# A change to a kernel

A Trainium2 kernel in Tile for eight cores. Each change is traced through the code before it is run; then its result is given, and at the end why.

## The inputs

From the reference program:

~~~python
kernel_name = 'mk_recurrent_d1_jaxref_r8_108117'
~~~

The reference program's inputs, by name, type and shape, before any split over the cores:

~~~text
L0_attn_x: bfloat16 [8, 512, 128]
L0_attn_Wq: bfloat16 [128, 128]
L0_attn_bq: bfloat16 [128]
L0_attn_Wdown: bfloat16 [128, 32]
L0_attn_bdown: bfloat16 [32]
L0_attn_Wup: bfloat16 [32, 256]
L0_attn_bup: bfloat16 [256]
L0_attn_Wout: bfloat16 [128, 128]
L0_attn_bout: bfloat16 [128]
L0_ffn_ln1_weight: bfloat16 [128]
L0_ffn_ln1_bias: bfloat16 [128]
L0_ffn_ln2_weight: bfloat16 [128]
L0_ffn_ln2_bias: bfloat16 [128]
L0_ffn_qkv_weight: bfloat16 [192, 128]
L0_ffn_proj_weight: bfloat16 [128, 128]
L0_ffn_router_weight: bfloat16 [128, 8]
L0_ffn_moe_w1: bfloat16 [8, 128, 256]
L0_ffn_moe_w2: bfloat16 [8, 256, 128]
~~~

## The kernel

This version passes the check below.

~~~python
import numpy as np
import ml_dtypes
from concourse import bass, mybir
from concourse import libnrt
BF = mybir.dt.bfloat16
F32 = mybir.dt.float32
HF = mybir.dt.float16
ACT = mybir.ActivationFunctionType
ALU = mybir.AluOpType
AX = mybir.AxisListType
EPS = 1e-05
CAP = 1280.0
NEG = -1.0e30
def input_shard_spec():
    return {"L0_attn_x": (None, ("core_a", "core_b", "hbm"), None)}
def _constants():
    p = np.arange(128)
    ident = np.eye(128, dtype=np.float32)
    same = p[:, None] // 32 == p[None, :] // 32
    strict = (same & (p[:, None] < p[None, :])).astype(np.float32)
    incl = (same & (p[:, None] <= p[None, :])).astype(np.float32)
    ind = np.zeros((128, 2, 8), np.float32)
    for sh in range(2):
        for s4 in range(4):
            ind[s4 * 32 : (s4 + 1) * 32, sh, sh * 4 + s4] = 1.0
    lo = np.zeros((4, 4, 8), np.float32)
    hi = np.zeros((4, 8, 8), np.float32)
    for s in range(4):
        lo[s, s + 1 :, :] = NEG
        hi[s, s + 5 :, :] = NEG
    mask = np.broadcast_to(np.concatenate([lo.reshape(-1), hi.reshape(-1)]), (128, 384))
    packed = np.concatenate([ident, strict, incl, ind.reshape(128, 16), mask], axis=1)
    pre = np.zeros((8, 64, 2, 128), np.float32)
    for c in range(8):
        for c2 in range(8):
            for s2 in range(8):
                for s in range(8):
                    if s2 < s or (s2 == s and c2 < c):
                        pre[c, c2 * 8 + s2, s // 4, (s % 4) * 32 : (s % 4 + 1) * 32] = 1.0
    return packed.astype(ml_dtypes.bfloat16), pre.reshape(8, 64, 256).astype(ml_dtypes.bfloat16)
def _routes(arm):
    rank = arm.logical % 8
    base = arm.logical - rank
    phys = [libnrt.logical_to_physical_core_id(base + r) for r in range(8)]
    masks = {r: libnrt.get_dma_mask_from_physical(phys[r], phys[0]) for r in range(1, 8)}
    return rank, libnrt.PhysicalAddress.from_phys(phys[0]), masks
def kernel(tc, ins, outs):
    nc = tc.nc
    out = outs[0]
    I = {k.replace("L0_", ""): v for k, v in ins.items()}
    packed_np, pre_np = _constants()
    packed_d = nc.inline_tensor(packed_np, name="packed_consts")
    pre_d = nc.inline_tensor(pre_np, name="prefix_masks")
    groups = [list(range(8))]
    isq = float(1.0 / np.sqrt(8.0))
    with (
        tc.sbuf_pool(name="sb", bufs=1) as sb,
        tc.psum_pool(name="psh", bufs=1) as psh,
        tc.psum_pool(name="psa", bufs=3) as psa,
        tc.psum_pool(name="psb", bufs=3) as psb,
    ):
        written_order = tc.manual_schedule(
            engines={mybir.EngineType.PE, mybir.EngineType.Activation, mybir.EngineType.DVE})
        written_order.__enter__()
        def T(shape, dt, name):
            return sb.tile(shape, dt, name=name)
        def A(shape, dt=F32):
            return psa.tile(shape, dt, tag="a", name="a")
        def B(shape, dt=F32):
            return psb.tile(shape, dt, tag="b", name="b")
        x = T([128, 4, 128], BF, "x")
        nc.sync.dma_start(
            out=x[:].rearrange("p (sh c) h -> p sh (c h)", sh=2),
            in_=I["attn_x"][:, :, :].rearrange("(sh s) (bh bl) h -> (s bh) sh (bl h)", sh=2, bl=2))
        cst = T([128, 784], BF, "cst")
        nc.scalar.dma_start(out=cst[:], in_=packed_d[:, :])
        ident = cst[:, 0:128]
        strict = cst[:, 128:256]
        incl = cst[:, 256:384]
        ind = cst[:, 384:400].rearrange("p (i s) -> p i s", i=2)
        mask_lo = cst[:, 400:528]
        mask_hi = cst[:, 528:784]
        wqkv = T([96, 2, 128], BF, "wqkv")
        nc.sync.dma_start(out=wqkv[:], in_=I["ffn_qkv_weight"][:, :].rearrange("(a o) h -> o a h", a=2))
        lnv = T([128, 4], BF, "lnv")
        for k, n in enumerate(["ffn_ln1_weight", "ffn_ln1_bias"]):
            nc.gpsimd.dma_start(out=lnv[:, k : k + 1], in_=I[n][:].unsqueeze(1))
        wdown = T([128, 32], BF, "wdown")
        nc.sync.dma_start(out=wdown[:], in_=I["attn_Wdown"][:, :])
        bdown = T([128, 1], BF, "bdown")
        nc.vector.memset(bdown[:], 1.0)
        nc.gpsimd.dma_start(out=bdown[0:32, :], in_=I["attn_bdown"][:].unsqueeze(1))
        wup = T([128, 256], BF, "wup")
        nc.gpsimd.memset(wup[:], 0.0)
        nc.sync.dma_start(out=wup[0:32, :], in_=I["attn_Wup"][:, :])
        nc.sync.dma_start(out=wup[32:33, :], in_=I["attn_bup"][:].unsqueeze(0))
        wq = T([128, 128], BF, "wq")
        nc.sync.dma_start(out=wq[:], in_=I["attn_Wq"][:, :])
        brow = T([128, 512], BF, "brow")
        nc.gpsimd.memset(brow[:], 0.0)
        nc.sync.dma_start(out=brow[0:1, 0:128], in_=I["attn_bq"][:].unsqueeze(0))
        wproj = T([128, 128], BF, "wproj")
        nc.sync.dma_start(out=wproj[:], in_=I["ffn_proj_weight"][:, :])
        for k, n in enumerate(["ffn_ln2_weight", "ffn_ln2_bias"]):
            nc.gpsimd.dma_start(out=lnv[:, k + 2 : k + 3], in_=I[n][:].unsqueeze(1))
        wr = T([128, 8], BF, "wr")
        nc.gpsimd.dma_start(out=wr[:], in_=I["ffn_router_weight"][:, :])
        w1 = T([128, 8, 256], BF, "w1")
        nc.sync.dma_start(out=w1[:], in_=I["ffn_moe_w1"][:, :, :].rearrange("e h f -> h e f"))
        pre = T([64, 2, 128], BF, "pre")
        pid = nc.gpsimd.partition_id()
        nc.gpsimd.dma_start(
            out=pre[:], in_=pre_d[bass.ds(pid, 1), :, :].rearrange("a k (i t) -> (a k) i t", i=2))
        w2 = T([128, 8, 2, 128], BF, "w2")
        nc.sync.dma_start(out=w2[:], in_=I["ffn_moe_w2"][:, :, :].rearrange("e (f a) h -> f e a h", a=2))
        wout = T([128, 128], BF, "wout")
        nc.sync.dma_start(out=wout[:], in_=I["attn_Wout"][:, :])
        bout = T([128, 128], BF, "bout")
        nc.sync.dma_start(out=bout[:], in_=I["attn_bout"][:].unsqueeze(0).to_broadcast([128, 128]))
        V, S, P, G = nc.vector, nc.scalar, nc.tensor, nc.gpsimd
        S.preload_act_table_set("natural_log_exp_and_others")
        wdT = T([128, 128], BF, "wdT")
        V.memset(wdT[:], 0.0)
        fill = T([128, 512], BF, "fill")
        V.memset(fill[:], 0.0)
        ones = T([128, 128], BF, "ones")
        V.memset(ones[:], 0.0)
        V.memset(ones[0:1, :], 1.0)
        eps1 = T([128, 2], F32, "eps1")
        V.memset(eps1[:, 0:1], EPS * EPS)
        V.memset(eps1[:, 1:2], EPS)
        iota8 = T([128, 4, 2, 8], F32, "iota8")
        G.iota(iota8[:], pattern=[[0, 8], [1, 8]], base=0, channel_multiplier=0, allow_small_or_imprecise_dtypes=True)
        idh = T([128, 128], HF, "idh")
        def warm(n, cols=512):
            warm_ps = B([128, cols])
            for _ in range(n):
                P.matmul(warm_ps[:], fill[:, 0:128], fill[:, 0:cols], start=True, stop=True)
        def mm(o, lhsT, rhs, start, stop):
            return P.matmul(o, lhsT, rhs, start=start, stop=stop, skip_group_check=True)
        def stats(src, n, name):
            st = T([128, n, 6], F32, name + "_st")
            mv = T([128, n, 2], F32, name + "_mv")
            for i in range(n):
                V.bn_stats(st[:, i, :], src[:, i, :])
            for i in range(n):
                V.bn_aggr(mv[:, i, :], st[:, i, :])
            return mv
        warm(7)
        S.copy(idh[:], ident)
        mv = stats(x, 4, "ln1")
        lv = T([128, 2, 4], F32, "lv")
        rs = T([128, 2, 4], F32, "rs")
        S.activation(lv[:, 0, :], mv[:, :, 1], ACT.Ln, bias=eps1[:, 0:1], scale=1.0 + EPS)
        S.activation(rs[:, 0, :], lv[:, 0, :], ACT.Exp, scale=-0.5)
        S.activation(lv[:, 1, :], mv[:, :, 1], ACT.Ln, bias=eps1[:, 1:2])
        S.activation(rs[:, 1, :], lv[:, 1, :], ACT.Exp, scale=-0.5)
        wt = T([128, 2, 192], BF, "wt")
        wtp = [A([128, 96], BF) for hh in range(2)]
        tv = [wtp[hh][:].rearrange("p (g c) -> p g c", g=2) for hh in range(2)]
        for hh in range(2):
            P.transpose(wtp[hh][:], wqkv[:, hh, :], ident[0:96, 0:96])
            S.copy(wt[:, hh, 0:64].rearrange("p (g c) -> p g c", g=2), tv[hh][:, :, 0:32])
            S.copy(wt[:, hh, 64:128].rearrange("p (g q d) -> p g q d", g=2, q=4),
                   tv[hh][:, :, 32:40].unsqueeze(2).to_broadcast([128, 2, 4, 8]))
        tpd = B([32, 128], BF)
        P.transpose(tpd[:], wdown[:], ident)
        S.copy(wdT[0:32, :], tpd[:])
        warm(1)
        wpn = T([128, 2, 128], BF, "wpn")
        for j in range(2):
            G.tensor_copy(wpn[:, :, j * 64 : (j + 1) * 64].rearrange("p a (d c) -> p a d c", d=8),
                          wproj[:].rearrange("p (a c d) -> p a d c", a=2, c=8))
        wp = T([128, 2, 2, 128], BF, "wp")
        G.memset(wp[:], 0.0)
        lnf = T([128, 4], F32, "lnf")
        xn = T([128, 4, 128], HF, "xn")
        xm = T([128, 4, 128], HF, "xm")
        lnT = T([128, 512], HF, "lnT")
        qk2 = T([128, 8, 128], HF, "qk2")
        v2 = T([128, 8, 8, 8], HF, "v2")
        def qk_heads(sh):
            pq = A([128, 4, 128])
            for s in range(4):
                for hh in range(2):
                    mm(pq[hh * 64 : (hh + 1) * 64, s, :], lnT[:, (sh * 4 + s) * 64 : (sh * 4 + s + 1) * 64],
                       wt[:, hh, 0:128], True, True)
            S.copy(qk2[:, sh * 4 : sh * 4 + 4, :], pq[:])
        wkv = T([128, 256], BF, "wkv")
        xnT = T([128, 512], BF, "xnT")
        for sh in range(2):
            tp = (A, B)[sh]([128, 256], HF)
            for bl in range(2):
                i = 2 * sh + bl
                V.tensor_scalar(xm[:, i, :], x[:, i, :], mv[:, i, 0:1], rs[:, 0, i : i + 1],
                                op0=ALU.subtract, op1=ALU.mult)
                P.transpose(tp[:].rearrange("h (s bl bh) -> h bl s bh", s=4, bl=2)[:, bl], xm[:, i, :], idh[:])
            if sh == 0:
                V.tensor_copy(lnf[:, 0:2], lnv[:, 0:2])
            S.activation(lnT[:, sh * 256 : (sh + 1) * 256], tp[:], ACT.Identity, bias=lnf[:, 1:2], scale=lnf[:, 0:1])
        for i in range(4):
            V.tensor_scalar(xn[:, i, :], x[:, i, :], mv[:, i, 0:1], rs[:, 1, i : i + 1],
                            op0=ALU.subtract, op1=ALU.mult)
        G.tensor_copy(lnf[:, 2:4], lnv[:, 2:4])
        pw = B([128, 2, 256])
        mm(pw[:, 0], wdT[:], wup[:], True, True)
        mm(pw[:, 1], bdown[:].to_broadcast([128, 128]), wup[:], True, True)
        def kv_weights(lo):
            for c, p, dst in ((0, 128, wkv[:, 0:256]), (1, 1, brow[0:1, 256:512])):
                pwv = pw[0:p, c].rearrange("p (g c) -> p g c", c=16)
                if lo:
                    S.copy(dst[:, 0:128].rearrange("p (g d) -> p g d", d=8), pwv[:, :, 0:8])
                else:
                    S.copy(dst[:, 128:256].rearrange("p (d g) -> p d g", d=8),
                           pwv[:, :, 8:16].rearrange("p g d -> p d g"))
        kv_weights(True)
        qk_heads(0)
        for hh in range(2):
            V.tensor_copy(wt[:, hh, 128:192].rearrange("p (d g q) -> p d g q", d=8, g=2),
                          tv[hh][:, :, 40:48].rearrange("p g d -> p d g").unsqueeze(3).to_broadcast([128, 8, 2, 4]))
        tp = B([128, 512], HF)
        for i in range(4):
            P.transpose(tp[:, i * 128 : (i + 1) * 128], xn[:, i, :], idh[:])
        V.tensor_copy(xnT[:], tp[:])
        qk_heads(1)
        def v_heads():
            pq = A([128, 8, 64])
            for s in range(8):
                for hh in range(2):
                    mm(pq[hh * 64 : (hh + 1) * 64, s, :], lnT[:, s * 64 : (s + 1) * 64], wt[:, hh, 128:192], True, True)
            S.copy(v2[:].rearrange("p t d h -> p t (d h)"), pq[:])
        st = {}
        def products(sh):
            nt, mask = ((4, mask_lo), (8, mask_hi))[sh]
            pr = T([128, 4, nt, 64], HF, f"pr2_{sh}")
            V.tensor_tensor(
                pr[:], qk2[:, sh * 4 : sh * 4 + 4, 0:64].unsqueeze(2).to_broadcast([128, 4, nt, 64]),
                qk2[:, 0:nt, 64:128].unsqueeze(1).to_broadcast([128, 4, nt, 64]), op=ALU.mult)
            st[sh] = (nt, mask, pr)
        def pair_scores(sh):
            nt, mask, pr = st[sh]
            sc = A([128, 4, nt, 8])
            scf = sc[:].rearrange("p s t h -> p (s t h)")
            mm(scf, ident, mask, True, False)
            for d in range(8):
                mm(scf, idh[:], pr[:].rearrange("p s t (h d) -> p (s t h) d", d=8)[:, :, d], False, d == 7)
            st[sh] = (nt, sc)
        def softmax(sh):
            nt, sc = st[sh]
            nm = T([128, 4, 8], BF, f"nm2_{sh}")
            V.tensor_reduce(nm[:], sc[:].rearrange("p s t h -> p s h t"), axis=AX.X, op=ALU.max, negate=True)
            mm(sc[:], ident, nm[:].unsqueeze(2).to_broadcast([128, 4, nt, 8]), False, True)
            e2 = T([128, 4, nt, 8], HF, f"e2_{sh}")
            S.activation(e2[:].rearrange("p s t h -> p (s t h)"), sc[:].rearrange("p s t h -> p (s t h)"),
                         ACT.Exp, scale=isq)
            st[sh] = (nt, e2)
        def denominator(sh):
            nt, e2 = st[sh]
            ao = A([128, 5, 64])
            zp = ao[:, 4, 0:32].rearrange("p (s h) -> p s h", h=8)
            for t in range(nt):
                mm(zp, idh[:], e2[:, :, t, :], t == 0, t == nt - 1)
            rz = T([128, 4, 8], F32, f"rz2_{sh}")
            S.activation(rz[:], zp, ACT.Ln)
            S.activation(rz[:], rz[:], ACT.Exp, scale=-1.0)
            st[sh] = (nt, e2, ao, rz)
        def values(sh, t0, t1):
            nt, e2, ao, rz = st[sh]
            for t in range(t0, t1):
                s0 = max(t - 4 * sh, 0)
                pv = T([128, 4 - s0, 8, 8], HF, f"pv{sh}_{t}")
                V.tensor_tensor(
                    pv[:], e2[:, s0:4, t, :].unsqueeze(2).to_broadcast([128, 4 - s0, 8, 8]),
                    v2[:, t].unsqueeze(1).to_broadcast([128, 4 - s0, 8, 8]), op=ALU.mult)
                mm(ao[:, s0:4, :], idh[:], pv[:].rearrange("p s d h -> p s (d h)"), t == 0, t == nt - 1)
        h1 = [psh.tile([128, 2, 128], F32, name=f"h1_{k}") for k in range(2)]
        xl = T([128, 4, 128], HF, "xl")
        l2T = T([128, 512], HF, "l2T")
        def project(sh):
            nt, e2, ao, rz = st[sh]
            aos = T([128, 4, 64], HF, f"aos{sh}")
            V.tensor_tensor(
                aos[:].rearrange("p s (d h) -> p s d h", d=8), ao[:, 0:4, :].rearrange("p s (d h) -> p s d h", d=8),
                rz[:].unsqueeze(2).to_broadcast([128, 4, 8, 8]), op=ALU.mult)
            aoT = T([128, 2, 128], HF, f"aoT{sh}")
            tp = A([128, 2, 128], HF)
            for m in range(2):
                P.transpose(tp[:, m, :], aos[:, 2 * m : 2 * m + 2, :].rearrange("p s c -> p (s c)"), idh[:])
            S.copy(aoT[:], tp[:])
            st[sh] = aoT
        def project_out(sh):
            aoT = st[sh]
            for s4 in range(4):
                for bl in range(2):
                    for hh in range(2):
                        c0 = hh * 64 + bl * 32
                        mm(h1[sh][s4 * 32 : (s4 + 1) * 32, bl, :], aoT[:, s4 // 2, c0 : c0 + 32],
                           wp[:, hh, s4 % 2, :], False, hh == 1)
        def ln2_stats(sh):
            mv2 = stats(h1[sh], 2, f"ln2{sh}")
            rb = T([128, 2], F32, f"rb{sh}")
            S.activation(rb[:], mv2[:, :, 1], ACT.Ln, bias=eps1[:, 1:2])
            S.activation(rb[:], rb[:], ACT.Exp, scale=-0.5)
            st[sh] = (mv2, rb)
        nmr = T([128, 2], F32, "nmr")
        def ln2_apply(sh):
            mv2, rb = st[sh]
            if sh == 0:
                V.scalar_tensor_tensor(nmr[:], mv2[:, :, 0], -1.0, rb[:], op0=ALU.mult, op1=ALU.mult)
            for i in range(2):
                if sh == 0:
                    S.activation(xl[:, i, :], h1[0][:, i, :], ACT.Identity, bias=nmr[:, i : i + 1], scale=rb[:, i : i + 1])
                else:
                    V.tensor_scalar(xl[:, 2 + i, :], h1[1][:, i, :], mv2[:, i, 0:1], rb[:, i : i + 1],
                                    op0=ALU.subtract, op1=ALU.mult)
        def ln2_transpose(sh):
            tp = A([128, 256], HF)
            for i in range(2):
                P.transpose(tp[:, i * 128 : (i + 1) * 128], xl[:, 2 * sh + i, :], idh[:])
            S.activation(l2T[:, sh * 256 : (sh + 1) * 256], tp[:], ACT.Identity, bias=lnf[:, 3:4], scale=lnf[:, 2:3])
        def logits(sh):
            lg = A([128, 2, 8])
            for i in range(2):
                mm(lg[:, i, :], l2T[:, (2 * sh + i) * 128 : (2 * sh + i + 1) * 128], wr[:], True, True)
            st[sh] = lg
        mx = T([128, 4, 8], F32, "mx")
        mi = T([128, 4, 8], mybir.dt.uint32, "mi")
        pick = T([128, 4, 2, 8], F32, "pick")
        sel = T([128, 2, 2, 8], BF, "sel")
        self_ = sel[:].rearrange("p a b e -> p (a b) e")
        def route(sh):
            lg = st[sh]
            for i in range(2):
                V.max(mx[:, 2 * sh + i, :], lg[:, i, :])
            for i in range(2):
                V.max_index(mi[:, 2 * sh + i, :], mx[:, 2 * sh + i, :], lg[:, i, :])
        def select():
            V.tensor_tensor(pick[:], iota8[:], mi[:, :, 0:2].unsqueeze(3).to_broadcast([128, 4, 2, 8]), op=ALU.is_equal)
            V.tensor_tensor(self_, pick[:, :, 0], pick[:, :, 1], op=ALU.add)
        q1 = T([128, 4, 128], BF, "q1")
        k1 = T([128, 4, 128], BF, "k1")
        v1 = T([128, 4, 128], BF, "v1")
        e1 = T([128, 4, 16, 9, 16], BF, "e1")
        rz1 = T([128, 4, 16], F32, "rz1")
        nm1 = T([128, 4, 16], BF, "nm1")
        pr1 = [T([128, 2048], BF, f"pr1_{i}") for i in range(4)]
        every = [pr1[k][:].rearrange("p (r f) -> p r f", r=8) for k in range(2)]
        av = T([128, 4, 128], BF, "av")
        def heads(dst, w, c, evac=True):
            pq = B([128, 4, 128])
            mm(pq[:], ones[:], brow[:, c : c + 128].unsqueeze(1).to_broadcast([128, 4, 128]), True, False)
            for i in range(4):
                mm(pq[:, i, :], xnT[:, i * 128 : (i + 1) * 128], w, False, i == 3)
            if evac:
                S.copy(dst[:], pq[:])
            return pq
        def qk(eng, i, h0, h1_):
            n = h1_ - h0
            eng.tensor_tensor(
                pr1[i][:, h0 * 128 : h1_ * 128].rearrange("p (h g d) -> p h g d", h=n, g=16),
                q1[:, i, h0 * 8 : h1_ * 8].rearrange("p (h d) -> p h d", d=8).unsqueeze(2).to_broadcast([128, n, 16, 8]),
                k1[:, i, :].rearrange("p (g d) -> p g d", d=8).unsqueeze(1).to_broadcast([128, n, 16, 8]),
                op=ALU.mult)
        sc1 = {}
        def fold_products(i):
            v = pr1[i][:].rearrange("p (c d) -> p c d", d=8)
            G.tensor_tensor(v[:, :, 0:4], v[:, :, 0:4], v[:, :, 4:8], op=ALU.add)
        def scores(i, d0, d1):
            first = i // 2 not in sc1
            if first:
                sc1[i // 2] = B([128, 2, 256])
            for d in range(d0, d1):
                mm(sc1[i // 2][:, i % 2, :], ident, pr1[i][:].rearrange("p (c d) -> p c d", d=8)[:, :, d],
                   first and d == 0, False)
        def soft1(k):
            sc = sc1[k]
            t = slice(2 * k, 2 * k + 2)
            V.tensor_reduce(nm1[:, t, :], sc[:].rearrange("p i (h g) -> p i h g", g=16), axis=AX.X, op=ALU.max, negate=True)
            mm(sc[:], ident, nm1[:, t, :].rearrange("p i h -> p (i h)").unsqueeze(2).to_broadcast([128, 32, 16]),
               False, True)
            return S.activation(e1[:, t, :, 8, :].rearrange("p i h g -> p (i h) g"),
                                sc[:].rearrange("p i (h g) -> p (i h) g", g=16), ACT.Exp, scale=isq)
        def weigh(eng, i, h0=0, h1_=16):
            n = h1_ - h0
            eng.tensor_tensor(
                e1[:, i, h0:h1_, 0:8, :], e1[:, i, h0:h1_, 8:9, :].to_broadcast([128, n, 8, 16]),
                v1[:, i, :].rearrange("p (d g) -> p d g", d=8).unsqueeze(1).to_broadcast([128, n, 8, 16]),
                op=ALU.mult)
        oc1 = {}
        e1p = T([128, 4, 144, 8], BF, "e1p")
        def fold(eng, i):
            v = e1[:, i].rearrange("p h d g -> p (h d) g")
            eng.tensor_tensor(e1p[:, i], v[:, :, 0:8], v[:, :, 8:16], op=ALU.add)
        quarter = set()
        def fold2(eng, i):
            eng.tensor_tensor(e1p[:, i, :, 0:4], e1p[:, i, :, 0:4], e1p[:, i, :, 4:8], op=ALU.add)
            quarter.add(i)
        def gather1(i):
            k = i // 2
            first = k not in oc1
            if first:
                oc1[k] = B([128, 2, 144])
            n = 4 if i in quarter else 8
            for g in range(n):
                mm(oc1[k][:, i % 2, :], ident, e1p[:, i, :, g], first and g == 0, not first and g == n - 1)
        def divide1(k):
            t = slice(2 * k, 2 * k + 2)
            rz = rz1[:, t, :].rearrange("p i h -> p (i h)")
            o = oc1[k][:].rearrange("p i (h d) -> p (i h) d", d=9)
            V.reciprocal(rz, o[:, :, 8])
            V.tensor_tensor(av[:, t, :].rearrange("p i (h d) -> p (i h) d", d=8), o[:, :, 0:8],
                            rz.unsqueeze(2).to_broadcast([128, 32, 8]), op=ALU.mult)
        avT = T([128, 512], BF, "avT")
        so = T([128, 4, 128], BF, "so")
        def output_transpose():
            tp = B([128, 512], BF)
            for i in range(4):
                P.transpose(tp[:, i * 128 : (i + 1) * 128], av[:, i, :], ident)
            V.tensor_copy(avT[:], tp[:])
        def output1():
            pso = B([128, 4, 128])
            for i in range(4):
                mm(pso[:, i, :], avT[:, i * 128 : (i + 1) * 128], wout[:], True, True)
            V.tensor_tensor(so[:], pso[:], bout[:].unsqueeze(1).to_broadcast([128, 4, 128]), op=ALU.add)
        gl = T([128, 2, 8, 2, 256], BF, "gl")
        w1v = w1[:].rearrange("p e (f a) -> p e a f", a=2)
        ov = out[:, :, :].rearrange("(sh s) (r bh bl) h -> sh s bh r (bl h)", sh=2, r=8, bl=2)
        w_ = T([128, 4, 8], F32, "w_")
        def fc1(k, e):
            f1 = A([128, 2, 256])
            for a in range(2):
                mm(f1[:, a, :], w1v[:, e, a, :], l2T[:, k * 256 : (k + 1) * 256], True, True)
            return S.activation(gl[:, k, e], f1[:], ACT.Gelu_apprx_tanh)
        f2s, fws = {}, {}
        def fc2(k, i, eg, e0=0, e1=4, banks=1):
            if e0 == 0:
                f2s[k, i, eg] = [(A if k else B)([128, 4 // banks, 128]) for _ in range(banks)]
            n = 4 // len(f2s[k, i, eg])
            for e in range(e0, e1):
                for a in range(2):
                    mm(f2s[k, i, eg][e // n][:, e % n, :], gl[:, k, eg * 4 + e, a, i * 128 : (i + 1) * 128],
                       w2[:, eg * 4 + e, a, :], a == 0, a == 1)
        def scale(k, i, eg, nv=4):
            f2 = f2s[k, i, eg]
            n = 4 // len(f2)
            fw = T([128, 4, 128], BF, f"fw{k}{eg}{i}")
            fws[k, i, eg] = fw
            w4 = w_[:, 2 * k + i, eg * 4 : eg * 4 + 4]
            if nv:
                V.tensor_tensor(fw[:, 0:nv], f2[0][:, 0:nv], w4[:, 0:nv].unsqueeze(2).to_broadcast([128, nv, 128]), op=ALU.mult)
            for e in range(nv, 4):
                S.activation(fw[:, e, :], f2[e // n][:, e % n, :], ACT.Copy, scale=w4[:, e : e + 1])
        def pair(eng, k, i, eg):
            fw = fws[k, i, eg]
            eng.tensor_tensor(fw[:, 0:2], fw[:, 0:2], fw[:, 2:4], op=ALU.add)
        def acc(k, i, eg, n=2):
            for e in range(n):
                mm(h1[k][:, i, :], ident, fws[k, i, eg][:, e, :], False, eg == 1 and e == n - 1)
        gate = T([128, 4, 128], BF, "gate")
        def silu(k, i0, i1):
            t = slice(2 * k + i0, 2 * k + i1)
            S.activation(gate[:, t, :], h1[k][:, i0:i1, :], ACT.Silu)
        def gated(k, i0, i1):
            t = slice(2 * k + i0, 2 * k + i1)
            V.tensor_tensor(gate[:, t, :], gate[:, t, :], so[:, t, :], op=ALU.mult)
        def residual(k, i0, i1):
            t = slice(2 * k + i0, 2 * k + i1)
            V.tensor_tensor(every[k][:, 0, i0 * 128 : i1 * 128], gate[:, t, :].rearrange("p i h -> p (i h)"),
                            x[:, t, :].rearrange("p i h -> p (i h)"), op=ALU.add)
        def store(k):
            for s in range(4):
                eng = nc.scalar if k and s % 2 else nc.sync
                eng.dma_start(out=ov[k, s], in_=every[k][s * 32 : (s + 1) * 32])
        heads(q1, wq[:], 0)
        heads(k1, wkv[:, 0:128], 256)
        v_heads()
        products(0)
        pair_scores(0)
        products(1)
        qk(G, 1, 8, 16)
        qk(G, 3, 0, 16)
        fold_products(3)
        kv_weights(False)
        for hh in range(2):
            tp = B([128, 128], BF)
            P.transpose(tp[:], wpn[:, hh, :], ident)
            S.copy(wp[0:64, hh, 0, :], tp[0:64, :])
            S.copy(wp[64:128, hh, 1, :], tp[64:128, :])
        pair_scores(1)
        softmax(0)
        v1_ps = heads(v1, wkv[:, 128:256], 384, False)
        qk(V, 0, 0, 16)
        denominator(0)
        softmax(1)
        for k in range(2):
            mm(h1[k][:], idh[:], xn[:, 2 * k : 2 * k + 2, :], True, False)
        scores(0, 0, 2)
        values(0, 0, 4)
        denominator(1)
        S.copy(v1[:], v1_ps[:])
        qk(V, 1, 0, 8)
        scores(0, 2, 4)
        values(1, 0, 2)
        scores(0, 4, 5)
        values(1, 2, 4)
        project(0)
        scores(0, 5, 6)
        values(1, 4, 6)
        scores(0, 6, 7)
        values(1, 6, 8)
        project_out(0)
        qk(V, 2, 0, 8)
        scores(0, 7, 8)
        scores(1, 0, 2)
        project(1)
        ln2_stats(0)
        scores(1, 2, 5)
        qk(V, 2, 8, 16)
        project_out(1)
        scores(1, 5, 8)
        ln2_apply(0)
        ln2_stats(1)
        scores(2, 0, 4)
        ln2_transpose(0)
        scores(2, 4, 6)
        soft1(0)
        scores(2, 6, 8)
        scores(3, 0, 4)
        logits(0)
        ln2_apply(1)
        ln2_transpose(1)
        weigh(G, 1, 8, 16)
        weigh(V, 0, 0, 2)
        last_exp = soft1(1)
        route(0)
        logits(1)
        warm(6, 256)
        route(1)
        select()
        pc = A([8, 8])
        for i in range(4):
            last_pc = mm(pc[:], ind[:, i // 2, :], sel[:, i // 2, i % 2, :], i == 0, i == 3)
        weigh(V, 0, 2, 6)
        cnt = T([8, 8], BF, "cnt")
        counted = V.tensor_copy(cnt[:], pc[:])
        S.preload_act_table_set("gelu_apprx_tanh_and_others")
        call = T([64, 8], BF, "call")
        exchange = tc.collective(replica_groups=groups, shared_outs=[call[:], pr1[0][:], pr1[1][:]], sems=3)
        cc = exchange.__enter__()
        inc = cc.remote_dma_broadcast_einops(call[:], cnt[:], remote_sem=cc.sems[0], repeat="R s e -> S (R s) e")
        sent = nc.cur_bb.bb.instructions[-1]
        cc.wait_inc(cc.sems[0], inc, acquire=[call[:]])
        after_sent = tc.issue_after(sent)
        after_sent.__enter__()
        dl = T([128, 4, 1], F32, "dl")
        th = T([128, 4, 1], F32, "th")
        w0 = T([128, 4, 8], F32, "w0")
        G.tensor_tensor(dl[:], mx[:, :, 0:1], mx[:, :, 1:2], op=ALU.subtract)
        G.tensor_tensor(w0[:], pick[:, :, 0], pick[:, :, 1], op=ALU.subtract)
        weigh(G, 2, 8, 16)
        rk = B([128, 2, 2, 8])
        mm(rk[:], strict, sel[:], True, False)
        mm(rk[:, :, 0, :], strict, sel[:, :, 1, :], False, False)
        mm(rk[:, :, 1, :], incl, sel[:, :, 0, :], False, False)
        weigh(V, 0, 6, 16)
        fold(V, 0)
        weigh(V, 1, 0, 8)
        fold(V, 1)
        fold2(G, 1)
        weigh(V, 2, 0, 8)
        fold(G, 2)
        fc1(0, 0)
        S.activation(th[:], dl[:], ACT.Tanh, scale=0.5)
        for e in range(1, 5):
            fc1(0, e)
        gather1(0)
        fc1(0, 5)
        fc2(0, 0, 0, 0, 1)
        V.scalar_tensor_tensor(w0[:], w0[:], 0.5, th[:].to_broadcast([128, 4, 8]), op0=ALU.mult, op1=ALU.mult)
        weigh(V, 3, 0, 4)
        V.scalar_tensor_tensor(w0[:], self_, 0.5, w0[:], op0=ALU.mult, op1=ALU.add)
        weigh(V, 3, 4, 16)
        fc1(0, 6)
        fc2(0, 0, 0, 1, 4)
        fc1(0, 7)
        for sh in range(2):
            mm(rk[:, sh], pre[:, sh, :], call[:].unsqueeze(1).to_broadcast([64, 2, 8]), False, sh == 1)
        V.scalar_tensor_tensor(w_[:], rk[:].rearrange("p a b e -> p (a b) e"), CAP, w0[:], op0=ALU.is_lt, op1=ALU.mult)
        fc1(1, 0)
        fc1(1, 1)
        gather1(1)
        divide1(0)
        fold(V, 3)
        scale(0, 0, 0)
        pair(G, 0, 0, 0)
        fold2(V, 2)
        fc1(1, 2)
        fc2(0, 1, 0, 0, 2)
        fc1(1, 3)
        fc2(0, 1, 0, 2, 4)
        fc1(1, 4)
        scale(0, 1, 0)
        pair(G, 0, 1, 0)
        fc1(1, 5)
        fc1(1, 6)
        gather1(3)
        fc1(1, 7)
        S.preload_act_table_set("silu_and_others")
        gather1(2)
        fc2(0, 0, 1)
        divide1(1)
        scale(0, 0, 1)
        pair(G, 0, 0, 1)
        fc2(0, 1, 1)
        scale(0, 1, 1, 0)
        pair(G, 0, 1, 1)
        output_transpose()
        fc2(1, 1, 0)
        scale(1, 1, 0)
        pair(G, 1, 1, 0)
        fc2(1, 0, 0)
        scale(1, 0, 0, 0)
        output1()
        acc(0, 0, 0)
        acc(0, 1, 0)
        acc(0, 0, 1)
        fc2(1, 0, 1)
        acc(0, 1, 1)
        fc2(1, 1, 1, banks=2)
        scale(1, 0, 1)
        silu(0, 0, 2)
        gated(0, 0, 2)
        acc(1, 1, 0)
        acc(1, 0, 0, 4)
        scale(1, 1, 1, 2)
        residual(0, 0, 2)
        acc(1, 0, 1, 4)
        acc(1, 1, 1, 4)
        silu(1, 0, 1)
        silu(1, 1, 2)
        gated(1, 0, 1)
        gated(1, 1, 2)
        residual(1, 0, 2)
        after_sent.__exit__(None, None, None)
        written_order.__exit__(None, None, None)
        for arm in tc.SwitchCoreId([mybir.EngineType.Pool], n=128):
            rank, dst, masks = _routes(arm)
            for k in range(2):
                if rank:
                    cc.remote_dma(
                        every[k][:, rank, :], every[k][:, 0, :], remote_sem=cc.sems[1 + k],
                        pid=dst.pnc, routing_id=dst.rid, dma_engine_mask=masks[rank])
                else:
                    cc.wait_inc(cc.sems[1 + k], sum(bin(m).count("1") for m in masks.values()), acquire=[pr1[k][:]])
        for k in range(2):
            store(k)
        exchange.__exit__(None, None, None)
~~~

## The check

Each version is built for the chip and then run in the instruction-level simulator with its race detector on. The run must end, and the outputs must be finite and agree with the reference within bounds. A version can fail by a data race, a semaphore race, a deadlock, NaN or inf, wrong values, a read of memory that it has not written, or a refusal by the build. The simulator fills memory that was never written with NaN and refuses most reads of bytes that still belong to an earlier tile. Tile gives a tile its slot at its first write; tiles of one tag take their slots in the order in which the code first writes them, while other ready work may be reordered; a deadlock over slots is found when the kernel is built.

## Change 1, to the kernel above

~~~diff
--- before.py
+++ after.py
@@ -101,16 +101,8 @@
         nc.sync.dma_start(out=brow[0:1, 0:128], in_=I["attn_bq"][:].unsqueeze(0))
         wproj = T([128, 128], BF, "wproj")
         nc.sync.dma_start(out=wproj[:], in_=I["ffn_proj_weight"][:, :])
-        for k, n in enumerate(["ffn_ln2_weight", "ffn_ln2_bias"]):
-            nc.gpsimd.dma_start(out=lnv[:, k + 2 : k + 3], in_=I[n][:].unsqueeze(1))
-        wr = T([128, 8], BF, "wr")
-        nc.gpsimd.dma_start(out=wr[:], in_=I["ffn_router_weight"][:, :])
         w1 = T([128, 8, 256], BF, "w1")
         nc.sync.dma_start(out=w1[:], in_=I["ffn_moe_w1"][:, :, :].rearrange("e h f -> h e f"))
-        pre = T([64, 2, 128], BF, "pre")
-        pid = nc.gpsimd.partition_id()
-        nc.gpsimd.dma_start(
-            out=pre[:], in_=pre_d[bass.ds(pid, 1), :, :].rearrange("a k (i t) -> (a k) i t", i=2))
         w2 = T([128, 8, 2, 128], BF, "w2")
         nc.sync.dma_start(out=w2[:], in_=I["ffn_moe_w2"][:, :, :].rearrange("e (f a) h -> f e a h", a=2))
         wout = T([128, 128], BF, "wout")
@@ -129,8 +121,6 @@
         eps1 = T([128, 2], F32, "eps1")
         V.memset(eps1[:, 0:1], EPS * EPS)
         V.memset(eps1[:, 1:2], EPS)
-        iota8 = T([128, 4, 2, 8], F32, "iota8")
-        G.iota(iota8[:], pattern=[[0, 8], [1, 8]], base=0, channel_multiplier=0, allow_small_or_imprecise_dtypes=True)
         idh = T([128, 128], HF, "idh")
         def warm(n, cols=512):
             warm_ps = B([128, cols])
@@ -146,39 +136,75 @@
             for i in range(n):
                 V.bn_aggr(mv[:, i, :], st[:, i, :])
             return mv
-        warm(7)
-        S.copy(idh[:], ident)
-        mv = stats(x, 4, "ln1")
+        lnf = T([128, 4], F32, "lnf")
+        xn = T([128, 4, 128], HF, "xn")
+        xm = T([128, 4, 128], HF, "xm")
+        lnT = T([128, 512], HF, "lnT")
+        qk2 = T([128, 8, 128], HF, "qk2")
+        v2 = T([128, 8, 8, 8], HF, "v2")
+        xnT = T([128, 512], BF, "xnT")
         lv = T([128, 2, 4], F32, "lv")
         rs = T([128, 2, 4], F32, "rs")
-        S.activation(lv[:, 0, :], mv[:, :, 1], ACT.Ln, bias=eps1[:, 0:1], scale=1.0 + EPS)
-        S.activation(rs[:, 0, :], lv[:, 0, :], ACT.Exp, scale=-0.5)
-        S.activation(lv[:, 1, :], mv[:, :, 1], ACT.Ln, bias=eps1[:, 1:2])
+        mvs = [stats(x[:, 2 * sh : 2 * sh + 2, :], 2, f"ln1{sh}") for sh in range(2)]
+        warm(7)
+        V.tensor_copy(lnf[:, 0:2], lnv[:, 0:2])
+        def root(v, sh, exp):
+            t = slice(2 * sh, 2 * sh + 2)
+            if exp:
+                S.activation(rs[:, v, t], lv[:, v, t], ACT.Exp, scale=-0.5)
+            elif v:
+                S.activation(lv[:, 1, t], mvs[sh][:, :, 1], ACT.Ln, bias=eps1[:, 1:2])
+            else:
+                S.activation(lv[:, 0, t], mvs[sh][:, :, 1], ACT.Ln, bias=eps1[:, 0:1], scale=1.0 + EPS)
+        root(0, 0, False)
+        S.copy(idh[:], ident)
+        root(0, 0, True)
+        root(0, 1, False)
+        root(1, 0, False)
+        root(0, 1, True)
+        root(1, 1, False)
         S.activation(rs[:, 1, :], lv[:, 1, :], ACT.Exp, scale=-0.5)
+        def normalise(eng, dst, v, i):
+            eng.tensor_scalar(dst[:, i, :], x[:, i, :], mvs[i // 2][:, i % 2, 0:1], rs[:, v, i : i + 1],
+                              op0=ALU.subtract, op1=ALU.mult)
+        for i in range(4):
+            normalise(G, xn, 1, i)
+        G.tensor_copy(lnf[:, 2:4], lnv[:, 2:4])
         wt = T([128, 2, 192], BF, "wt")
         wtp = [A([128, 96], BF) for hh in range(2)]
         tv = [wtp[hh][:].rearrange("p (g c) -> p g c", g=2) for hh in range(2)]
         for hh in range(2):
             P.transpose(wtp[hh][:], wqkv[:, hh, :], ident[0:96, 0:96])
-            S.copy(wt[:, hh, 0:64].rearrange("p (g c) -> p g c", g=2), tv[hh][:, :, 0:32])
-            S.copy(wt[:, hh, 64:128].rearrange("p (g q d) -> p g q d", g=2, q=4),
-                   tv[hh][:, :, 32:40].unsqueeze(2).to_broadcast([128, 2, 4, 8]))
         tpd = B([32, 128], BF)
         P.transpose(tpd[:], wdown[:], ident)
+        lnT_ps = [A([128, 256], HF), B([128, 256], HF)]
+        for i in range(4):
+            normalise(V, xm, 0, i)
+            P.transpose(lnT_ps[i // 2][:].rearrange("h (s bl bh) -> h bl s bh", s=4, bl=2)[:, i % 2], xm[:, i, :], idh[:])
+        for hh in range(2):
+            S.copy(wt[:, hh, 0:64].rearrange("p (g c) -> p g c", g=2), tv[hh][:, :, 0:32])
+        S.activation(lnT[:, 0:256], lnT_ps[0][:], ACT.Identity, bias=lnf[:, 1:2], scale=lnf[:, 0:1])
+        for hh in range(2):
+            V.tensor_copy(wt[:, hh, 64:128].rearrange("p (g q d) -> p g q d", g=2, q=4),
+                          tv[hh][:, :, 32:40].unsqueeze(2).to_broadcast([128, 2, 4, 8]))
+        V.tensor_scalar(lnT[:, 256:512], lnT_ps[1][:], lnf[:, 0:1], lnf[:, 1:2], op0=ALU.mult, op1=ALU.add)
         S.copy(wdT[0:32, :], tpd[:])
-        warm(1)
         wpn = T([128, 2, 128], BF, "wpn")
         for j in range(2):
             G.tensor_copy(wpn[:, :, j * 64 : (j + 1) * 64].rearrange("p a (d c) -> p a d c", d=8),
                           wproj[:].rearrange("p (a c d) -> p a d c", a=2, c=8))
         wp = T([128, 2, 2, 128], BF, "wp")
         G.memset(wp[:], 0.0)
-        lnf = T([128, 4], F32, "lnf")
-        xn = T([128, 4, 128], HF, "xn")
-        xm = T([128, 4, 128], HF, "xm")
-        lnT = T([128, 512], HF, "lnT")
-        qk2 = T([128, 8, 128], HF, "qk2")
-        v2 = T([128, 8, 8, 8], HF, "v2")
+        for k, n in enumerate(["ffn_ln2_weight", "ffn_ln2_bias"]):
+            nc.gpsimd.dma_start(out=lnv[:, k + 2 : k + 3], in_=I[n][:].unsqueeze(1))
+        wr = T([128, 8], BF, "wr")
+        nc.gpsimd.dma_start(out=wr[:], in_=I["ffn_router_weight"][:, :])
+        pre = T([64, 2, 128], BF, "pre")
+        pid = nc.gpsimd.partition_id()
+        nc.gpsimd.dma_start(
+            out=pre[:], in_=pre_d[bass.ds(pid, 1), :, :].rearrange("a k (i t) -> (a k) i t", i=2))
+        iota8 = T([128, 4, 2, 8], F32, "iota8")
+        G.iota(iota8[:], pattern=[[0, 8], [1, 8]], base=0, channel_multiplier=0, allow_small_or_imprecise_dtypes=True)
         def qk_heads(sh):
             pq = A([128, 4, 128])
             for s in range(4):
@@ -187,24 +213,6 @@
                        wt[:, hh, 0:128], True, True)
             S.copy(qk2[:, sh * 4 : sh * 4 + 4, :], pq[:])
         wkv = T([128, 256], BF, "wkv")
-        xnT = T([128, 512], BF, "xnT")
-        for sh in range(2):
-            tp = (A, B)[sh]([128, 256], HF)
-            for bl in range(2):
-                i = 2 * sh + bl
-                V.tensor_scalar(xm[:, i, :], x[:, i, :], mv[:, i, 0:1], rs[:, 0, i : i + 1],
-                                op0=ALU.subtract, op1=ALU.mult)
-                P.transpose(tp[:].rearrange("h (s bl bh) -> h bl s bh", s=4, bl=2)[:, bl], xm[:, i, :], idh[:])
-            if sh == 0:
-                V.tensor_copy(lnf[:, 0:2], lnv[:, 0:2])
-            S.activation(lnT[:, sh * 256 : (sh + 1) * 256], tp[:], ACT.Identity, bias=lnf[:, 1:2], scale=lnf[:, 0:1])
-        for i in range(4):
-            V.tensor_scalar(xn[:, i, :], x[:, i, :], mv[:, i, 0:1], rs[:, 1, i : i + 1],
-                            op0=ALU.subtract, op1=ALU.mult)
-        G.tensor_copy(lnf[:, 2:4], lnv[:, 2:4])
-        pw = B([128, 2, 256])
-        mm(pw[:, 0], wdT[:], wup[:], True, True)
-        mm(pw[:, 1], bdown[:].to_broadcast([128, 128]), wup[:], True, True)
         def kv_weights(lo):
             for c, p, dst in ((0, 128, wkv[:, 0:256]), (1, 1, brow[0:1, 256:512])):
                 pwv = pw[0:p, c].rearrange("p (g c) -> p g c", c=16)
@@ -213,16 +221,19 @@
                 else:
                     S.copy(dst[:, 128:256].rearrange("p (d g) -> p d g", d=8),
                            pwv[:, :, 8:16].rearrange("p g d -> p d g"))
-        kv_weights(True)
         qk_heads(0)
+        pw = B([128, 2, 256])
+        mm(pw[:, 0], wdT[:], wup[:], True, True)
+        mm(pw[:, 1], bdown[:].to_broadcast([128, 128]), wup[:], True, True)
         for hh in range(2):
             V.tensor_copy(wt[:, hh, 128:192].rearrange("p (d g q) -> p d g q", d=8, g=2),
                           tv[hh][:, :, 40:48].rearrange("p g d -> p d g").unsqueeze(3).to_broadcast([128, 8, 2, 4]))
+        qk_heads(1)
+        kv_weights(True)
         tp = B([128, 512], HF)
         for i in range(4):
             P.transpose(tp[:, i * 128 : (i + 1) * 128], xn[:, i, :], idh[:])
         V.tensor_copy(xnT[:], tp[:])
-        qk_heads(1)
         def v_heads():
             pq = A([128, 8, 64])
             for s in range(8):
@@ -471,12 +482,12 @@
             for s in range(4):
                 eng = nc.scalar if k and s % 2 else nc.sync
                 eng.dma_start(out=ov[k, s], in_=every[k][s * 32 : (s + 1) * 32])
+        products(0)
         heads(q1, wq[:], 0)
         heads(k1, wkv[:, 0:128], 256)
-        v_heads()
-        products(0)
         pair_scores(0)
         products(1)
+        v_heads()
         qk(G, 1, 8, 16)
         qk(G, 3, 0, 16)
         fold_products(3)
~~~

### Trace

1. The hunks in order.
   - Loads: the DMAs into `lnv[:, 2:4]`, `wr` and `pre`, plus the `iota8` iota, leave the head of the kernel and are reinserted after `G.memset(wp[:], 0.0)`.
   - LN1: `mv` for four blocks becomes `mvs`, two tiles of two blocks. `root` splits the Ln/Exp work over `lv` and `rs`. `xn` moves from VectorE to GpSimd, and `G.tensor_copy(lnf[:, 2:4], lnv[:, 2:4])` moves up with it. `lnT_ps` takes one slot of tag "a" and one of tag "b". The second half of `lnT` and part of `wt` go to VectorE. `warm(1)` is dropped.
   - `pw`, its two matmuls and `kv_weights(True)` move after `qk_heads(0)`; `qk_heads(1)` moves before the `xn` transposes.
   - `products(0)` moves ahead of `heads`, and `v_heads` goes after `products(1)`.

2. LN1 statistics. `stats(x[:, 0:2, :], 2, "ln10")` and `stats(x[:, 2:4, :], 2, "ln11")` make `[128, 2, 2]` tiles. Block i=0 reads `mvs[0][:, 0, 0:1]`, i=2 reads `mvs[1][:, 0, 0:1]`, and i=3 reads `mvs[1][:, 1, 0:1]`: the right means. The names "ln10_*" and "ln11_*" do not meet "ln20_*" and "ln21_*". No printed line still uses the old outer `mv`.

3. Are all columns of `rs` written before use? `root(0,0,True)` writes `rs[:,0,0:2]` and `root(0,1,True)` writes `rs[:,0,2:4]`. `lv[:,1,0:2]` and `lv[:,1,2:4]` come from `root(1,0,False)` and `root(1,1,False)`; one Exp then fills `rs[:,1,:]`. Every reader of `rs` comes later in the code, so Tile has a writer to order it after. Complete.

4. Can the written order of ACT, DVE and PE lock?
   - ACT issues Ln (needs DVE stats), the `idh` copy (needs `cst`), then Exp. It next waits on `wtp`, which PE fills without `xm`, and afterwards on `lnT_ps[0]`.
   - PE runs both `wtp` transposes and `tpd`, then the `xm` transposes. These need `idh` and DVE's `xm`, both preceded only by work already satisfiable.
   - DVE runs the stats, the `lnf` copy, `xm` 0..3, then the `wt` copies, which wait for ACT's copies from the same banks.
   
   No cycle.

5. Slots of tag "a", three of them: `wtp[0]`, `wtp[1]`, `lnT_ps[0]`. The fourth, `pq` of `qk_heads(0)`, needs one freed. `lnT_ps[0]` is last read by the ACT `S.activation(lnT[:, 0:256], ...)`, ahead of the `qk2` copy. `qk_heads(1)` comes after the `wt[:, hh, 128:192]` copies, the last readers of both `wtp` tiles. Later, `sc` of `pair_scores(0)`, the `v_heads` tile and `sc` of `pair_scores(1)` are at most three, and `qk2` evacuation precedes them. It fits.

6. Slots of tag "b": `warm_ps`, `tpd`, `lnT_ps[1]`, then `pw`, which takes the slot of `warm_ps` once its seven matmuls end. The `xn` transpose tile follows; `tpd` was read by `S.copy(wdT[0:32, :], tpd[:])`, earlier in ACT order. `heads` for `q1` and `k1` reuse slots freed by `lnT_ps[1]` and that `tp`, while `pw` stays until `kv_weights(False)`. The two `wpn` transposes follow. No slot is waited for by its own releaser.

7. Bank conflicts: `wtp[hh]` is read by ACT (`0:32`) and by DVE (`32:40`, `40:48`). The Trainium skill's PSUM page says simultaneous reads by two engines of one bank and quadrant collide. Tile tracks same-bank accesses of different engines within a tensor, and the ACT reads are written first, so the pair is serialised. `lnT_ps[0]` and `lnT_ps[1]` lie in different slots, so ACT's read of one and DVE's read of the other are in different banks. Closed.

8. Operands of the new instructions: `normalise(G, xn, 1, i)` touches `x`, `mvs`, `rs` and `xn`, all SBUF, so GpSimd's exclusion from PSUM is not met. Both pointer scalars are fp32. DVE's `V.tensor_scalar(lnT[:, 256:512], lnT_ps[1][:], lnf..., ...)` has one PSUM tensor; `scalar*in + bias` has the same meaning as the ACT form it replaces.

9. Moved reads: who writes `lnf[:, 0:2]` first? `V.tensor_copy(lnf[:, 0:2], lnv[:, 0:2])` comes after the `ffn_ln1_*` DMAs, which stay at the head for k=0 and k=1 (columns 0 and 1). Good.

10. Who writes `lnv[:, 2:4]` before `G.tensor_copy(lnf[:, 2:4], lnv[:, 2:4])`? The copy now stands directly after the four `normalise(G, xn, 1, i)` calls. The only writers of columns 2 and 3 are `nc.gpsimd.dma_start(out=lnv[:, k + 2 : k + 3], ...)`, k=0 and 1, and their head-of-kernel lines were removed. Their new place is after `G.memset(wp[:], 0.0)`, some thirty lines below the copy.

11. Could the scheduler put the DMA first, since Pool is outside `manual_schedule`? Tile derives dependencies from access history in written order. At the copy, history for columns 2:4 holds no write, so there is no RAW edge. The later DMA writes bytes an earlier instruction reads, so it gets a WAR edge and waits for the copy. The copy therefore precedes the data on every schedule.

12. Could those bytes be valid some other way? `lnv` is `T([128, 4], BF)` in a `bufs=1` pool under its own name, with no memset; the ln1 DMAs cover columns 0 and 1 only. Columns 2:4, four bytes per partition, have never been written at the copy. `lnf[:, 2:4]` is not rewritten later, and `ln2_transpose` uses it as scale and bias for `l2T`.

13. Other moves. `wr`, `pre` and `iota8` are read in `logits`, the `rk` matmuls and `select`, all after their new places. `products(0)` reads all of its `qk2` part after both `qk_heads`; `v_heads` precedes `values`. These are sound.

14. Weighing: one fault, certain on every schedule. The Pool copy reads `lnv[:, 2:4]` before any write, early in the run, well before the outputs. Unwritten SBUF is NaN-filled, so if the read itself were let through, NaN would follow through `lnf` into `l2T`; the cause met first is the read of unwritten memory. The forecast is a failure of that kind, with NaN the nearest alternative.

Verdict before the run: it reads memory that it has not written, or goes out of bounds (chance of passing: 3 in 100).

### Result

The version read memory that it had not written, or went out of bounds.

~~~text
concourse.bass_interp.WorkerFailure: Worker process crashed during simulation: 1 (exit code 1), 2 (exit code 1), 3 (exit code 1), 4 (exit code 1), 5 (exit code 1), 6 (exit code 1), 7 (exit code 1), 8 (exit code 1)
Worker 1 raised RuntimeError: Attempt to read data for sbuf tensor lnv_114 (id: 9) accessed memory that's uninitialized
(The other workers' errors are in this exception's `raised`, and on stderr.)
~~~

## Trying a fix

Steps 10 to 12 found it: `lnv_114` (id 9) in Worker 1's message is `lnv`, whose columns 2:4 `G.tensor_copy(lnf[:, 2:4], lnv[:, 2:4])` reads before their relocated DMAs. The copy must follow those loads; moving it keeps them late, as the change intends.

~~~diff
--- before.py
+++ after.py
@@ -170,5 +170,4 @@
         for i in range(4):
             normalise(G, xn, 1, i)
-        G.tensor_copy(lnf[:, 2:4], lnv[:, 2:4])
         wt = T([128, 2, 192], BF, "wt")
         wtp = [A([128, 96], BF) for hh in range(2)]
@@ -206,4 +205,5 @@
         iota8 = T([128, 4, 2, 8], F32, "iota8")
         G.iota(iota8[:], pattern=[[0, 8], [1, 8]], base=0, channel_multiplier=0, allow_small_or_imprecise_dtypes=True)
+        G.tensor_copy(lnf[:, 2:4], lnv[:, 2:4])
         def qk_heads(sh):
             pq = A([128, 4, 128])
~~~

With the copy written after both `ffn_ln2_*` loads, Tile has a write to order it after, and `ln2_transpose` still reads `lnf[:, 2:4]` much later. No tile is added and no PE, ACT or DVE instruction moves, so the slot order that already built is unchanged. The other moved loads precede their readers. The remaining risk is a later race or numerical fault that the early stop hid. Chance of passing: 91 in 100.

The patched version passed the check.

The pass confirms that `G.tensor_copy(lnf[:, 2:4], lnv[:, 2:4])` works below both `ffn_ln2_*` loads, and that no further fault stops the check. It does not test the other hunks alone, and the patched version was not run on a chip. The patch cures the fault. It gives up one part of the change, the copy's early place: the copy now follows the late loads and the `iota8` iota. Writing both `ffn_ln2_*` loads above the early copy would also give it a writer, but would give up their late place.

## Why change 1 failed

The rule comes from the code's written order: Tile draws dependencies from accesses already traced. A read with no earlier write of its columns waits for none, and a load written below it waits for the read instead. In the first kernel both loads stood near the head, above the copy, and that order protected it.

A chip would be harmed: the copy would take whatever SBUF held, for the router and the experts to use. That harm follows from the code; it was not run on a chip.

The trace in hindsight. The forecast was right, in its verdict and in the kind of failure. Steps 10 to 12 decided it, and they hold: the removed head loads, the absent dependency, and no other writer of columns 2:4.

The result agrees with step 11, that the load could not run first. The patched version, which differs from the failing one only in the copy's place, built and ran to the end, so the slot and cycle doubts of steps 4 to 6 brought no deadlock.

To carry over. When a load is moved later, or a read of what it loads is moved earlier, check column by column that each range read has a writer above it in written order, since Tile orders a read only after writes already traced.
